# A change to a kernel

A Trainium2 kernel in Tile for eight cores. Each change is traced through the code before it is run; then its result is given, and at the end why.

## The inputs

From the reference program:

~~~python
kernel_name = 'mk_sandwich_d1_jaxref_r4_c8a413'
~~~

The reference program's inputs, by name, type and shape, before any split over the cores:

~~~text
L0_attn_X: bfloat16 [4, 1024, 256]
L0_attn_q1_w: bfloat16 [256, 256]
L0_attn_k1_w: bfloat16 [256, 256]
L0_attn_k2_w: bfloat16 [256, 256]
L0_attn_gw_w: bfloat16 [1, 16]
L0_attn_sw_w: bfloat16 [1, 16]
L0_attn_c_proj_w: bfloat16 [256, 256]
L0_ffn_wqkv: bfloat16 [2, 256, 1536]
L0_ffn_q_scale: bfloat16 [2, 64]
L0_ffn_k_scale: bfloat16 [2, 64]
L0_ffn_wo: bfloat16 [2, 512, 256]
L0_ffn_ln_g: bfloat16 [2, 256]
L0_ffn_ln_b: bfloat16 [2, 256]
L0_ffn_w1: bfloat16 [2, 256, 1364]
L0_ffn_b1: bfloat16 [2, 1364]
L0_ffn_w2: bfloat16 [2, 682, 256]
L0_ffn_b2: bfloat16 [2, 256]
~~~

## The kernel

This version passes the check below. Parts that the changes do not touch are left out, as marked.

~~~python
import contextlib
import ml_dtypes
import numpy as np
import concourse.bass as bass
from concourse import mybir
from concourse.replica_groups import get_cc_xor_peer_info
_DT = mybir.dt
BF = _DT.bfloat16
F32 = _DT.float32
ACTF = mybir.ActivationFunctionType
ALU = mybir.AluOpType
AX = mybir.AxisListType
POOL = mybir.EngineType.Pool
GROUPS = [list(range(8))]
BIG = -1.0e30
DBG = None
LNEXP = "natural_log_exp_and_others"
def input_shard_spec():
    return {
        "L0_attn_X": (("core_a", "core_b"), None, None),
        "L0_attn_q1_w": ("hbm", None),
        "L0_attn_k1_w": ("hbm", None),
        "L0_attn_k2_w": ("hbm", None),
    }
def _dbg(nc, name, ap):
    if DBG is not None:
        DBG(nc, name, ap)
class _Pack:
    def __init__(self):
        self.parts, self.off, self.n = [], {}, 0
    def add(self, name, arr):
        arr = np.asarray(arr, np.float32)
        a = np.zeros((128, arr.shape[1]), np.float32)
        a[: arr.shape[0]] = arr
        self.off[name] = (self.n, arr.shape[1])
        self.parts.append(a)
        self.n += arr.shape[1]
    def array(self):
        return np.concatenate(self.parts, axis=1)
def _tables():
    p = np.arange(128)
    eye = np.eye(128)
    A = _Pack()
    A.add("ident", eye)
    A.add("tri", p[:, None] <= p[None, :])
    blk = np.zeros((128, 8))
    blk[p, p // 16] = 1
    A.add("blk", blk)
    e_ = np.arange(128)
    A.add("rep16", (e_[:16, None] == p[None, :] % 16))
    r32 = e_[:32, None] == p[None, :] % 32
    A.add("repe", r32 & ((p[None, :] // 32) % 2 == 0))
    A.add("repo", r32 & ((p[None, :] // 32) % 2 == 1))
    A.ess = A.n
    A.add("cd", eye - 1.0 / 256)
    A.add("co", np.full((128, 128), -1.0 / 256))
    A.add("mean", np.full((128, 128), 1.0 / 256))
    A.add("ones", np.ones((128, 1)))
    ip = p % 32
    c = np.arange(160)
    ok = (c[None, :] >= ip[:, None]) & (c[None, :] <= ip[:, None] + 128)
    m = np.where(ok, 0.0, BIG)
    A.add("mask", np.concatenate([m, m], 1))
    A.add("bd32", (p[:, None] // 32) == (p[None, :] // 32))
    oh = np.zeros((128, 256))
    for q in range(2):
        for r in range(2):
            oh[64 * r + q, q * 128 : q * 128 + 128] = 1
    A.add("oneh", oh)
    bd = (p[:, None] // 16) == (p[None, :] // 16)
    A.add("bdm", bd)
    dn = np.where(p[None, :] >= p[:, None], 0.0, BIG)
    up = np.where(p[:, None] >= p[None, :], 0.0, BIG)
    A.add("maskT", np.concatenate([dn, up], 1))
    packs = []
    for hs in range(2):
        B = _Pack()
        d = 64
        half = np.arange(0, d, 2, dtype=np.float64)
        inv = 1.0 / 10000.0 ** (half / d)
        t = hs * 512 + np.arange(512, dtype=np.float64)
        fr = t[:, None] * inv[None, :]
        base = (half + 0.4 * d) / (1.4 * d)
        power = (t - 512) / 64.0
        sc = base[None, :] ** power[:, None]
        cos, sin = np.cos(fr), np.sin(fr)
        for nm, a in (
            ("cq", cos * sc * 8.0),
            ("sq", sin * sc * 8.0),
            ("ck", cos / sc),
            ("sk", sin / sc),
        ):
            sg = np.where((p // 32) % 2 == 0, -1.0, 1.0)[:, None] if nm[0] == "s" else 1.0
            B.add(nm, np.tile(a.T, (4, 1)) * sg)
        j = 32 * (p // 32)[:, None] - 128 + c[None, :]
        m0 = np.where((j < 0) & (hs == 0), BIG, m)
        m0 = np.concatenate([m0, m0], 1)
        B.add("mask0", m0)
        B.add("maskT0", np.concatenate([dn, up if hs else np.full((128, 128), BIG)], 1))
        packs.append(B)
    C = []
    for hs in range(2):
        f = np.zeros((128, 8), np.float32)
        even = ((p // 16) % 2 == 0).astype(np.float32)
        f[:, 0] = even
        f[:, 1] = 1 - even
        f[:, 2] = -0.25 * even
        f[:, 3] = -0.25 * (1 - even)
        f[:, 4] = hs
        f[:, 5] = 1e-5
        f[:, 6] = 1e-37
        C.append(f)
    return A, packs, np.stack(C)
def kernel(tc, ins, outs):
    nc = tc.nc
    V, S, G, T = nc.vector, nc.scalar, nc.gpsimd, nc.tensor
    out = outs[0]
    A, BP, CF = _tables()
    bf = ml_dtypes.bfloat16
    ta = nc.inline_tensor(A.array().astype(bf), name="tab_a")
    tb = nc.inline_tensor(np.stack([b.array() for b in BP]).astype(bf), name="tab_b")
    tf = nc.inline_tensor(CF, name="tab_f")
    trif = nc.inline_tensor(
        np.concatenate(
            [(np.arange(128)[:, None] <= np.arange(128)[None, :]), np.ones((128, 128))], 1
        ).astype(np.float32),
        name="tab_trif",
    )
    hs = nc.sync.partition_id() % 2
    hsv = nc.vector.partition_id() % 2
    hsa = nc.scalar.partition_id() % 2
    with (
        tc.sbuf_pool(name="const", bufs=1) as cp,
        tc.sbuf_pool(name="wts", bufs=1) as wp,
        tc.sbuf_pool(name="work", bufs=2) as wk,
        tc.psum_pool(name="psum", bufs=2) as pp,
    ):
        S.preload_act_table_set(LNEXP)
        def ps(tag, shape=(128, 512), dt=F32, bufs=2):
            return pp.tile(list(shape), dt, name=f"ps_{tag}", tag=tag, bufs=bufs)
        s1_cm = tc.sbuf_pool(name="s1", bufs=1)
        s1 = s1_cm.__enter__()
        X = ins["L0_attn_X"]
        xp = s1.tile([128, 8, 256], BF, name="xp")
        ca = cp.tile([128, A.n], BF, name="ca")
        cf = cp.tile([128, 8], F32, name="cf")
        tr = cp.tile([128, 256], F32, name="tr")
        for g in range(4):
            nc.sync.dma_start(
                out=xp[:, g * 2 : g * 2 + 2, :],
                in_=X[0, g * 256 : g * 256 + 256, :].rearrange("(c p) f -> p c f", p=128),
            )
        nc.scalar.dma_start(out=cf[:], in_=tf[bass.ds(hsa, 1), :, :].rearrange("a p f -> (a p) f"))
        nc.sync.dma_start(out=ca[:, 0 : A.ess], in_=ta[:, 0 : A.ess])
        def K(name, rows=128):
            o, n = A.off[name]
            return ca[0:rows, o : o + n]
        def warm(ap, n=1):
            for _ in range(n):
                T.matmul(ap, K("ident"), ca[:, 0:512], start=True, stop=True, skip_group_check=True)
        wn = {}
        for i, nm in enumerate(("q1", "k1", "k2")):
            w = wp.tile([128, 256], BF, name=f"{nm}n")
            for hf in range(2):
                off = (hs * 128) if hf == 0 else ((1 - hs) * 128)
                nc.sync.dma_start(out=w[:, hf * 128 : hf * 128 + 128], in_=ins[f"L0_attn_{nm}_w"][:, bass.ds(off, 128)])
            wn[nm] = w
        gs = wp.tile([16, 2], BF, name="gs")
        with nc.allow_non_contiguous_dma(reason="tiny"):
            for i, nm in enumerate(("gw", "sw")):
                nc.sync.dma_start(out=gs[:, i : i + 1], in_=ins[f"L0_attn_{nm}_w"][0:1, :].rearrange("a e -> e a"))
        nc.sync.dma_start(out=tr[:], in_=trif[:, :])
        nc.sync.dma_start(out=ca[:, A.ess :], in_=ta[:, A.ess :])
        scl = wp.tile([32, 2, 2, 2], BF, name="scl")
        with nc.allow_non_contiguous_dma(reason="per-partition columns"):
            for i, nm in enumerate(("q_scale", "k_scale")):
                for l in range(2):
                    nc.sync.dma_start(out=scl[:, i, l, :], in_=ins[f"L0_ffn_{nm}"][l].rearrange("(h p) -> p h", p=32))
        cpn = wp.tile([128, 2, 256], BF, name="cpn")
        for hf in range(2):
            off = (hs * 128) if hf == 0 else ((1 - hs) * 128)
            nc.sync.dma_start(
                out=cpn[:, :, hf * 128 : hf * 128 + 128],
                in_=ins["L0_attn_c_proj_w"][:, bass.ds(off, 128)].rearrange("(m p) f -> p m f", p=128),
            )
        cb = cp.tile([128, BP[0].n], BF, name="cb")
        nc.sync.dma_start(out=cb[:], in_=tb[bass.ds(hs, 1), :, :].rearrange("a p f -> (a p) f"))
        def KB(name):
            o, n = BP[0].off[name]
            return cb[:, o : o + n]
        xr = cp.tile([128, 4, 256], BF, name="xr")
        nc.sync.dma_start(out=xr[:], in_=X[0, bass.ds(hs * 512, 512), :].rearrange("(c p) f -> p c f", p=128))
        oth = cp.tile([128, 512], BF, name="oth")
        hx = [cp.tile([128, 16], BF, name=f"hx{l}") for l in range(2)]
        hp = [cp.tile([128, 16], BF, name=f"hp{l}") for l in range(2)]
        vr = [cp.tile([128, 8, 65], BF, name=f"vr{l}") for l in range(2)]
        kTs = [cp.tile([128, 4, 640], BF, name=f"kT{l}") for l in range(2)]
        fin = [cp.tile([128, 8, 256], BF, name=f"fin{c}") for c in range(4)]
        shared = [oth[:]] + [t[:] for t in hx + hp + vr + fin] + [t[:, i, 0:128] for t in kTs for i in range(4)]
        with tc.collective(replica_groups=GROUPS, shared_outs=shared, sems=11) as cc:
            sem_o, sem_hx0, sem_hx1, sem_hp0, sem_hp1, sem_kv0, sem_kv1 = cc.sems[:7]
            sem_hx, sem_hp, sem_kv = (sem_hx0, sem_hx1), (sem_hp0, sem_hp1), (sem_kv0, sem_kv1)
            sem_f = cc.sems[7:]
            def pair_send(pieces, sem):
                for arm in tc.SwitchCoreId([POOL], n=512):
                    pi = get_cc_xor_peer_info(arm.logical, 1, node_id_4=arm.node_id_4)
                    for dst, src_of in pieces:
                        cc.remote_dma(
                            dst,
                            src_of(arm.logical % 2),
                            remote_sem=sem,
                            pid=pi.peer_pid,
                            routing_id=pi.peer_routing_id,
                            dma_engine_mask=0xFFFF,
                        )
            def pair_recv(dst, sem):
                cc.wait_inc(sem, 16, acquire=[dst])
            def rstd_of(var_ap, shape, name):
                ln = wk.tile(shape, F32, name=f"{name}_ln")
                S.activation(ln[:], var_ap, ACTF.Ln, bias=cf[:, 5:6])
                rs = wk.tile(shape, F32, name=f"{name}_rs")
                S.activation(rs[:], ln[:], ACTF.Exp, scale=-0.5)
                return rs
            xn = s1.tile([128, 8, 256], BF, name="xn")
            xnT = s1.tile([128, 2, 1024], BF, name="xnT")
            for g in range(2):
                mv = wk.tile([128, 4, 2], F32, name="mv0")
                for i in range(4):
                    c = g * 4 + i
                    st = wk.tile([128, 6], F32, name="st0")
                    V.bn_stats(st[:], xp[:, c, :])
                    V.bn_aggr(mv[:, i, :], st[:])
                rs = rstd_of(mv[:, :, 1], [128, 4], "r0")
                nm = wk.tile([128, 4], F32, name="nm0")
                V.scalar_tensor_tensor(nm[:], mv[:, :, 0], -1.0, rs[:], ALU.mult, ALU.mult)
                for i in range(4):
                    c = g * 4 + i
                    V.tensor_scalar(
                        xn[:, c, 0:128], xp[:, c, bass.ds(hsv * 128, 128)], mv[:, i, 0:1], rs[:, i : i + 1], ALU.subtract, ALU.mult
                    )
                    S.activation(
                        xn[:, c, 128:256], xp[:, c, bass.ds((1 - hsa) * 128, 128)], ACTF.Identity, bias=nm[:, i : i + 1], scale=rs[:, i : i + 1]
                    )
                for k in range(2):
                    tp = ps("a", (128, 512), BF)
                    for i in range(4):
                        T.transpose(tp[:, i * 128 : i * 128 + 128], xn[:, g * 4 + i, k * 128 : k * 128 + 128], K("ident"))
                    S.activation(xnT[:, k, g * 512 : g * 512 + 512], tp[:], ACTF.Copy)
            xsh = s1.tile([128, 8, 128], BF, name="xsh")
            G.memset(xsh[:, 7, :], 0.0)
            nc.sync.dma_start(out=xsh[0:127, :, :], in_=xn[1:128, :, 0:128])
            nc.sync.dma_start(out=xsh[127:128, 0:7, :], in_=xn[0:1, 1:8, 0:128])
            W = []
            for l in range(2):
                d = {}
                src = ins["L0_ffn_wqkv"][l].rearrange("(k p) f -> p k f", p=128)
                stg = s1.tile([128, 2, 1024], BF, name=f"stg{l}")
                nc.sync.dma_start(out=stg[:], in_=src[:, :, 0:1024])
                d["wv"] = wp.tile([128, 2, 512], BF, name=f"wv{l}")
                nc.sync.dma_start(out=d["wv"][:], in_=src[:, :, 1024:1536])
                d["wqk"] = wp.tile([128, 2, 4, 2, 128], BF, name=f"wqk{l}")
                d["stg"] = stg
                d["wo"] = wp.tile([128, 4, 256], BF, name=f"wo{l}")
                nc.sync.dma_start(out=d["wo"][:], in_=ins["L0_ffn_wo"][l].rearrange("(k p) f -> p k f", p=128))
                d["w1"] = wp.tile([128, 2, 1364], BF, name=f"w1{l}")
                nc.sync.dma_start(out=d["w1"][:], in_=ins["L0_ffn_w1"][l].rearrange("(k p) f -> p k f", p=128))
                d["w2"] = wp.tile([128, 6, 256], BF, name=f"w2{l}")
                nc.sync.dma_start(out=d["w2"][:, 0:5, :], in_=ins["L0_ffn_w2"][l, 0:640, :].rearrange("(k p) f -> p k f", p=128))
                nc.sync.dma_start(out=d["w2"][0:42, 5, :], in_=ins["L0_ffn_w2"][l, 640:682, :])
                d["b1"] = wp.tile([128, 2, 6], BF, name=f"b1{l}")
                with nc.allow_non_contiguous_dma(reason="per-partition columns"):
                    for z in range(2):
                        b1 = ins["L0_ffn_b1"][l, z * 682 : z * 682 + 682]
                        nc.sync.dma_start(out=d["b1"][:, z, 0:5], in_=b1[0:640].rearrange("(i p) -> p i", p=128))
                        nc.sync.dma_start(out=d["b1"][0:42, z, 5:6], in_=b1[640:682].rearrange("(i p) -> p i", p=42))
                W.append(d)
            cols = wp.tile([128, 3, 2, 2], BF, name="cols")
            with nc.allow_non_contiguous_dma(reason="per-partition columns"):
                for i, nm in enumerate(("ln_g", "ln_b", "b2")):
                    for l in range(2):
                        nc.sync.dma_start(out=cols[:, i, l, :], in_=ins[f"L0_ffn_{nm}"][l].rearrange("(k p) -> p k", p=128))
            colsf = wp.tile([128, 3, 2, 2], F32, name="colsf")
            G.tensor_copy(colsf[:], cols[:])
            wT = {}
            for nm in ("q1", "k1", "k2"):
                tp = ps("a", (128, 512), BF)
                for k in range(2):
                    T.transpose(tp[:, k * 128 : k * 128 + 128], wn[nm][:, k * 128 : k * 128 + 128], K("ident"))
                w = wp.tile([128, 2, 128], BF, name=f"{nm}T")
                S.activation(w[:].rearrange("p k f -> p (k f)"), tp[:, 0:256], ACTF.Copy)
                wT[nm] = w
            cpT = wp.tile([128, 2, 256], BF, name="cpT")
            tp = ps("a", (128, 512), BF)
            for k in range(2):
                for m in range(2):
                    T.transpose(
                        tp[:, k * 256 + m * 128 : k * 256 + m * 128 + 128], cpn[:, m, k * 128 : k * 128 + 128], K("ident")
                    )
            S.activation(cpT[:].rearrange("p k f -> p (k f)"), tp[:], ACTF.Copy)
            gsf = wp.tile([128, 2], F32, name="gsf")
            gsp = ps("o", (128, 2))
            T.matmul(gsp[:], K("rep16", 16), gs[:], start=True, stop=True)
            V.tensor_copy(gsf[:], gsp[:])
            gwb = wp.tile([128, 8], BF, name="gwb")
            V.tensor_scalar(gwb[:], K("blk"), gsf[:, 0:1], None, ALU.mult)
            swb = wp.tile([128, 8], BF, name="swb")
            V.tensor_scalar(swb[:], K("blk"), gsf[:, 1:2], None, ALU.mult)
            kkp = ps("a", (128, 16))
            for k in range(2):
                T.matmul(kkp[:, k * 8 : k * 8 + 8], wn["k1"][:, k * 128 : k * 128 + 128], swb[:], start=True, stop=True)
            kk = wp.tile([128, 16], BF, name="kk")
            V.tensor_copy(kk[:], kkp[:])
            gp = pp.tile([128, 8, 16], F32, name="gp", tag="s", bufs=1)
            for c in range(8):
                T.matmul(gp[:, c, 0:8], xnT[:, 0, c * 128 : c * 128 + 128], gwb[:], start=True, stop=True)
                for k in range(2):
                    T.matmul(
                        gp[:, c, 8:16], xnT[:, k, c * 128 : c * 128 + 128], kk[:, k * 8 : k * 8 + 8], start=(k == 0), stop=(k == 1)
                    )
            ge = s1.tile([128, 8, 16], F32, name="ge")
            V.tensor_scalar(ge[:], gp[:], -80.0, None, ALU.max)
            S.activation(ge[:], ge[:], ACTF.Exp, scale=-1.0)
            V.tensor_scalar(ge[:], ge[:], 1.0, None, ALU.add)
            sg = s1.tile([128, 8, 16], F32, name="sg")
            V.reciprocal(sg[:], ge[:])
            Rg = s1.tile([128, 8, 8], F32, name="Rg")
            V.tensor_tensor(Rg[:], gp[:, :, 8:16], sg[:, :, 8:16], ALU.mult)
            lg = s1.tile([128, 8, 8], F32, name="lg")
            V.tensor_scalar(lg[:], sg[:, :, 0:8], 1e-6, None, ALU.max)
            S.activation(lg[:], lg[:], ACTF.Ln)
            cs = pp.tile([128, 8, 8], F32, name="cs", tag="t", bufs=1)
            T.matmul(cs[:], tr[:, 0:128], lg[:], start=True, stop=False, skip_group_check=True)
            for j in range(7):
                T.matmul(
                    cs[:, j + 1 : 8, :],
                    tr[:, 128:256],
                    lg[:, j : j + 1, :].to_broadcast([128, 7 - j, 8]),
                    start=False,
                    stop=(j == 6),
                    skip_group_check=True,
                )
            Gc = s1.tile([128, 8, 8], F32, name="Gc")
            V.tensor_scalar(Gc[:], cs[:], -30.0, 30.0, ALU.max, ALU.min)
            gc_exp = S.activation(Gc[:], Gc[:], ACTF.Exp)
            V.tensor_scalar(Gc[:], Gc[:], 1e-6, None, ALU.add)
            RG = s1.tile([128, 8, 8], F32, name="RG")
            V.reciprocal(RG[:], Gc[:])
            V.tensor_tensor(RG[:], RG[:], Rg[:], ALU.mult)
            Vs = s1.tile([128, 8, 128], BF, name="Vs")
            for g in range(2):
                gsl = slice(g * 4, g * 4 + 4)
                V.tensor_tensor(
                    Vs[:, gsl, :].rearrange("p c (h e) -> p c h e", h=8),
                    xn[:, gsl, 0:128].rearrange("p c (h e) -> p c h e", h=8),
                    RG[:, gsl, :].unsqueeze(3).to_broadcast([128, 4, 8, 16]),
                    ALU.mult,
                )
            QT = s1.tile([128, 2, 1024], BF, name="QT")
            QmT = s1.tile([128, 2, 1024], BF, name="QmT")
            Qf = s1.tile([128, 2, 1024], BF, name="Qf")
            KT = s1.tile([128, 1024], BF, name="KT")
            K2T = s1.tile([128, 1024], BF, name="K2T")
            Kt = s1.tile([128, 8, 128], BF, name="Kt")
            K2t = s1.tile([128, 8, 128], BF, name="K2t")
            for g in range(2):
                sl = slice(g * 512, g * 512 + 512)
                pq = ps("o", (128, 512))
                for k in range(2):
                    T.matmul(pq[:], wT["q1"][:, k, :], xnT[:, k, sl], start=(k == 0), stop=(k == 1))
                S.activation(Qf[:, 0, sl], pq[:], ACTF.Copy)
                V.scalar_tensor_tensor(Qf[:, 1, sl], Qf[:, 0, sl], 0.02, Qf[:, 0, sl], ALU.mult, ALU.min)
                for i, dst in enumerate((QT, QmT)):
                    for e in range(2):
                        V.tensor_scalar(dst[:, e, sl], Qf[:, i, sl], cf[:, e : e + 1], None, ALU.mult)
                pk = ps("a")
                for k in range(2):
                    T.matmul(pk[:], wT["k1"][:, k, :], xnT[:, k, sl], start=(k == 0), stop=(k == 1))
                S.activation(KT[:, sl], pk[:], ACTF.Copy)
                pt = ps("a")
                for i in range(4):
                    for k in range(2):
                        T.matmul(
                            pt[:, i * 128 : i * 128 + 128],
                            xnT[:, k, (g * 4 + i) * 128 : (g * 4 + i) * 128 + 128],
                            wT["k1"][:, k, :],
                            start=(k == 0),
                            stop=(k == 1),
                        )
                S.activation(Kt[:, g * 4 : g * 4 + 4, :], pt[:].rearrange("p (c f) -> p c f", c=4), ACTF.Copy)
            s2 = 0.02 / 16.0
            for g in range(2):
# ... lines 392 to 430 left out
            def scores(kT, qT, c2, name):
                sm = [None] * 4
                sps = [pp.tile([128, 2, 2, 2, 128], F32, name="sp2", tag=tg, bufs=1) for tg in ("s", "t")]
# ... lines 434 to 445 left out
                for r in range(4):
                    sp = sps[r // 2][:, r % 2]
                    m = s1.tile([128, 2, 2, 128], BF, name="sm", tag=f"sm{r}", bufs=7)
                    cnt[0] += 1
                    if cnt[0] % 8 in (0, 3, 5):
# ... lines 451 to 455 left out
                        )
                    else:
                        S.activation(m[:], sp, ACTF.Copy)
                        G.affine_select(
# ... lines 460 to 469 left out
            def attend(op, c, i, qf, st, sm, vt):
                if c > 0:
                    T.matmul(op[:, i, :], Qf[:, qf, c * 128 : c * 128 + 128], st[:, c, :], start=True, stop=False, skip_group_check=True)
                for h in range(8):
                    T.matmul(
                        op[:, i, 16 * h : 16 * h + 16],
                        sm[h // 2][:, c % 2, h % 2, :],
                        vt[:, c, 16 * h : 16 * h + 16],
                        start=(c == 0 and h == 0),
                        stop=(h == 7),
                        skip_group_check=True,
                    )
            st1, st2 = (s1.tile([128, 8, 128], BF, name=f"st{i}") for i in (1, 2))
# ... lines 483 to 486 left out
            O1 = s1.tile([128, 8, 128], BF, name="O1")
            E = s1.tile([128, 8, 128], BF, name="E")
# ... lines 489 to 501 left out
            O2 = s1.tile([128, 8, 128], BF, name="O2")
            oT = cp.tile([128, 1024], BF, name="oT")
            for g in range(2):
# ... lines 505 to 515 left out
                for i in range(4):
                    n = 127 if i == 3 else 128
                    T.matmul(
                        tp[:, i * 128 + 1 : i * 128 + 1 + n], O2[:, g * 4 + i, :], K("ident")[:, 0:n], start=False, stop=True, skip_group_check=True
# ... lines 520 to 531 left out
            scf = wp.tile([128, 2, 2, 2], F32, name="scf")
# ... lines 533 to 538 left out
            scn = wp.tile([128, 2, 2], F32, name="scn")
# ... lines 540 to 542 left out
            def rotary_tables(l):
                tab = tpool[l].tile([128, 4, 2, 512], BF, name=f"tab{l}")
                for i, nm in enumerate(("cq", "sq", "ck", "sk")):
                    for hf in range(2):
                        sc = scn[:, i // 2, l : l + 1] if (i % 2 == 1 and hf == 0) else scf[:, i // 2, l, hf : hf + 1]
                        V.tensor_scalar(tab[:, i, hf, :], KB(nm), sc, None, ALU.mult)
                tabs[l] = tab
            rotary_tables(0)
            own = cp.tile([128, 512], BF, name="own")
            V.tensor_copy(own[:], oT[:, bass.ds(hsv * 512, 512)])
            pair_send([(oth[:], lambda h: oT[:, (1 - h) * 512 : (1 - h) * 512 + 512])], sem_o)
            def scale_w1(eng, l):
                for k in range(2):
                    eng.tensor_scalar(W[l]["w1"][:, k, :], W[l]["w1"][:, k, :], colsf[:, 0, l, k : k + 1], None, ALU.mult)
            for l in range(2):
                d = W[l]
                bp = ps("o", (128, 2, 6))
                for z in range(2):
                    for i in range(6):
                        n = 42 if i == 5 else 128
                        o = z * 682 + i * 128
                        for k in range(2):
                            T.matmul(bp[0:n, z, i : i + 1], d["w1"][:, k, o : o + n], cols[:, 1, l, k : k + 1], start=(k == 0), stop=(k == 1))
                bc = wp.tile([128, 2, 6], F32, name=f"bc{l}")
# ... lines 567 to 578 left out
            xT = cp.tile([128, 2, 513], BF, name="xT0")
            x1 = cp.tile([128, 4, 256], F32, name="x1")
            def halo_send(xt, rcv, sem):
                pair_send([(rcv[:], lambda h: xt[:, 1, 497:513])], sem)
            def halo_recv(xt, rcv, sem):
                pair_recv(rcv[:], sem)
                V.tensor_scalar(xt[:, 1, 0:1], rcv[:, 15:16], cf[:, 4:5], None, ALU.mult)
            def ln_rows(src, name):
                st = wk.tile([128, 6], F32, name=f"{name}_st")
                V.bn_stats(st[:], src)
                mv = wk.tile([128, 2], F32, name=f"{name}_mv")
                V.bn_aggr(mv[:], st[:])
                rs = rstd_of(mv[:, 1:2], [128, 1], name)
                return mv, rs
            def ln2(srcs, name):
                mv = wk.tile([128, 2, 2], F32, name=f"{name}_mv")
                for j, src in enumerate(srcs):
                    st = wk.tile([128, 6], F32, name=f"{name}_st")
                    V.bn_stats(st[:], src)
                    V.bn_aggr(mv[:, j, :], st[:])
                return mv, rstd_of(mv[:, :, 1], [128, 2], name)
            yps = {}
            for h2 in (1, 0):
                yp = ps("a", (128, 2, 256))
                for c in (2 * h2 + 1, 2 * h2):
                    for k, src in enumerate((own, oth)):
                        T.matmul(yp[:, c % 2, :], src[:, c * 128 : c * 128 + 128], cpT[:, k, :], start=(k == 0), stop=(k == 1))
                yps[h2] = yp
            for h2 in (1, 0):
                yp = yps[h2]
                mv, rs = ln2([yp[:, c % 2, :] for c in (0, 1)], "l1")
                for j in range(2):
                    c = 2 * h2 + j
                    yn = wk.tile([128, 256], F32, name="yn")
# ... lines 613 to 616 left out
                for j in range(2):
                    c = 2 * h2 + j
                    f0 = wk.tile([128, 256], BF, name="f0")
# ... lines 620 to 628 left out
            for w in range(4):
                for p in range(2):
                    t = ff.tile([128, 128], BF, name=f"m4_{w}{p}")
# ... lines 632 to 634 left out
            for l in range(2):
                vs = [ff.tile([128, 8, 65], BF, name=f"v{l}_{w}")[:] for w in range(4)]
# ... lines 637 to 640 left out
            for l in range(2):
# ... lines 642 to 644 left out
                qT = ff.tile([128, 4, 512], BF, name=f"qT{l}")
                xpT = ff.tile([128, 2, 513], BF, name=f"xp{l}")
                def vw(w):
                    return vr[l][:] if w < 0 else vts[l][w]
                def qkv(bt):
                    t0 = bt * 256
                    hcols = (slice(1 + t0, 257 + t0), slice(t0, t0 + 256))
                    raws, rots, rrs = [], [], []
                    for x in range(2):
                        raw = fw.tile([128, 4, 256], BF, name="raw")
                        ss = ps("o", (128, 2, 256))
                        for hf in range(2):
# ... lines 657 to 660 left out
                            sq = fw.tile([128, 2, 256], BF, name=f"sq{hf}", tag=f"sq{hf}")
# ... lines 662 to 668 left out
                        lns = fw.tile([128, 2, 256], F32, name="lns")
                        rr = fw.tile([128, 2, 256], BF, name=f"rr{x}")
                        with tc.issue_after(behind.ins) if behind is not None else contextlib.nullcontext():
                            S.activation(lns[:], ss[:], ACTF.Ln, bias=cf[:, 6:7])
                            S.activation(rr[:], lns[:], ACTF.Exp, scale=-0.5)
                        raws.append(raw)
                        rrs.append(rr)
                        tA = fw.tile([128, 4, 256], BF, name="tA")
                        tB = fw.tile([128, 4, 256], BF, name="tB")
# ... lines 678 to 690 left out
                        )
                        dst = qT[:, :, t0 : t0 + 256] if x == 0 else kT[:, :, 128 + t0 : 384 + t0]
                        V.tensor_copy(dst, tB[:])
                        for s_ in range(4):
                            ab = s_ % 2
                            o_ = s_ + 1 - 2 * ab
                            nc.sync.dma_start(
                                out=dst[32 * o_ : 32 * o_ + 32, 2 * ab : 2 * ab + 2, :], in_=tB[32 * s_ : 32 * s_ + 32, 2 - 2 * ab : 4 - 2 * ab, :]
                            )
# ... lines 700 to 705 left out
                def scores_max(w, p):
                    sp = pp.tile([128, 2, 512], F32, name="sp", tag="s", bufs=1)
                    mk = K("mask") if w else KB("mask0")
                    for rr_ in range(2):
                        T.matmul(sp[:, rr_, 0:320], K("ident"), mk, start=True, stop=False, skip_group_check=True)
# ... lines 711 to 734 left out
                    mT = fw.tile([128, 128], BF, name="mT", bufs=3)
                    V.tensor_copy(mT[:], tp[:])
                    mTs[w, p] = mT
                def probs(w, p):
                    mT = mTs[w, p]
                    st = pp.tile([128, 2, 2, 2, 128], F32, name="st", tag="t", bufs=1)
                    mk = K("maskT") if w else KB("maskT0")
                    for rr_ in range(2):
                        T.matmul(
# ... lines 744 to 776 left out
                    pt = fw.tile([128, 4, 2, 128], BF, name="pt", bufs=3)
                    pts[w, p] = pt
                    return S.activation(pt[:], st[:].rearrange("p r q c f -> p (r q) c f"), ACTF.Exp)
                def values(w, p):
                    pt = pts[w, p]
                    av = ps("o", (128, 2, 2, 65))
                    for q in range(2):
                        for rr_ in range(2):
                            h = 4 * q + 2 * rr_ + p
                            for cp_ in range(2):
                                T.matmul(
                                    av[:, q, rr_, :], pt[:, rr_ * 2 + q, cp_, :], vw(w - cp_)[:, h, :], start=(cp_ == 0), stop=(cp_ == 1), skip_group_check=True
                                )
                    rc = fw.tile([128, 2, 2], F32, name="rc")
                    V.reciprocal(rc[:], av[:, :, :, 64])
                    if p == 0:
                        ots[w] = fw.tile([128, 4, 128], BF, name="ob")
                    ob = ots[w]
                    V.tensor_tensor(
                        ob[:].rearrange("p (q r) (z f) -> p q r z f", q=2, z=2)[:, :, :, p, :],
                        av[:, :, :, 0:64],
                        rc[:].unsqueeze(3).to_broadcast([128, 2, 2, 64]),
                        ALU.mult,
                    )
                    if p == 1:
                        tp = ps("o", (128, 4, 128), BF)
                        for t in range(4):
                            T.transpose(tp[:, t, :], ob[:, t, :], K("ident"))
                        ot = fw.tile([128, 4, 128], BF, name="ot")
                        S.activation(ot[:], tp[:], ACTF.Copy)
                        wp_ = ps("a", (128, 2, 128))
                        for m in range(2):
                            for t in range(4):
                                T.matmul(
                                    wp_[:, m, :], d["wo"][:, t, m * 128 : m * 128 + 128], ot[:, t, :], start=(t == 0), stop=(t == 3), skip_group_check=True
                                )
                        sl = slice(1 + w * 128, 129 + w * 128)
                        V.tensor_tensor(xpT[:, :, sl], wp_[:], xT[:, :, sl], ALU.add)
                        if w == 3:
                            halo_send(xpT, hp[l], sem_hp[l])
                xN = ff.tile([128, 2, 513], BF, name=f"xn{l}")
                hns = {}
                ln_last = [None]
                split = 255 if l == 0 else 256
                spans = {0: (0, split), 1: (split, 512 - split)}
                hgs, yps2, hid = {}, {}, [None]
                def pair(N, tag="a"):
                    if N <= 256:
                        t = ps(tag, (128, 2, 256))
                        return [t[:, m, 0:N] for m in range(2)], [(t[:, :, 0:N], slice(0, 2))]
                    ts = [ps(tag, (128, 512)) for _ in range(2)]
                    return [t[:, 0:N] for t in ts], [(t[:, 0:N].unsqueeze(1), slice(m, m + 1)) for m, t in enumerate(ts)]
                def norm(hb):
                    if hb == 0:
                        halo_recv(xpT, hp[l], sem_hp[l])
                    t0, N = spans[hb]
                    hc = (xpT[:, 0, 1 + t0 : 1 + t0 + N], xpT[:, 1, t0 : t0 + N])
                    ms, parts = pair(N)
                    for m in range(2):
                        for k in range(2):
                            T.matmul(ms[m], K("cd") if k == m else K("co"), hc[k], start=(k == 0), stop=(k == 1), skip_group_check=True)
                    sq = fw.tile([128, 2, 257], BF, name="lsq", tag="sq0")
                    for ap, sl in parts:
                        S.activation(sq[:, sl, 0:N], ap, ACTF.Square)
                    vp = ps("o", (128, 512))
                    for m in range(2):
                        T.matmul(vp[:, 0:N], K("mean"), sq[:, m, 0:N], start=(m == 0), stop=(m == 1))
                    lnv = fw.tile([128, 257], F32, name="lnv")
                    S.activation(lnv[:, 0:N], vp[:, 0:N], ACTF.Ln, bias=cf[:, 5:6])
                    ln_last[0] = S.activation(lnv[:, 0:N], lnv[:, 0:N], ACTF.Exp, scale=-0.5)
                    hn = fw.tile([128, 2, 257], BF, name="hn")
                    for ap, sl in parts:
                        V.tensor_tensor(hn[:, sl, 0:N], ap, lnv[:, 0:N].unsqueeze(1).to_broadcast([128, sl.stop - sl.start, N]), ALU.mult)
                    hns[hb] = hn
                def hidden(hb, i):
                    t0, N = spans[hb]
                    hn = hns[hb]
                    if i == 0:
                        hgs[hb] = fw.tile([128, 6, 257], BF, name="hg")
                    hg = hgs[hb]
                    n = 42 if i == 5 else 128
                    j = (6 * (1 - hb) + i) % 3
                    if j == 2:
                        ag = [ps("o", (128, 512)) for _ in range(2)]
                    else:
                        ag2 = pp.tile([128, 2, 512], F32, name="ag", tag=("s", "t")[j], bufs=1)
                        ag = [ag2[:, z] for z in range(2)]
                    if hb == 1 and i == 3:
                        warm(ag[0], 3)
                        warm(ag[1], 3)
                    for z in (1, 0):
                        o = z * 682 + i * 128
                        for k in range(2):
                            T.matmul(ag[z][0:n, 0:N], d["w1"][:, k, o : o + n], hn[:, k, 0:N], start=(k == 0), stop=(k == 1), skip_group_check=True)
                    gg = fw.tile([128, 257], BF, name="gg")
                    act = S.activation(gg[0:n, 0:N], ag[1][0:n, 0:N], ACTF.Gelu, bias=d["bc"][0:n, 6 + i : 7 + i])
                    hid[0] = V.scalar_tensor_tensor(hg[0:n, i, 0:N], ag[0][0:n, 0:N], d["bc"][0:n, i : i + 1], gg[0:n, 0:N], ALU.add, ALU.mult)
                    return act
                def project(hb, i):
                    t0, N = spans[hb]
                    if i == 0:
                        yps2[hb] = pair(N)
                    ms, parts = yps2[hb]
                    n = 42 if i == 5 else 128
                    for m in range(2):
                        T.matmul(
                            ms[m], d["w2"][0:n, i, m * 128 : m * 128 + 128], hgs[hb][0:n, i, 0:N], start=(i == 0 and (m == 0 or N > 256)), stop=(i == 5), skip_group_check=True
                        )
                    if i == 5:
                        for m in range(2):
                            V.scalar_tensor_tensor(
                                xN[:, m, 1 + t0 : 1 + t0 + N], ms[m], colsf[:, 2, l, m : m + 1], xpT[:, m, 1 + t0 : 1 + t0 + N], ALU.add, ALU.add
                            )
                units = [(w, p) for w in (3, 2, 1, 0) for p in range(2)]
                halo_recv(xT, hx[l], sem_hx[l])
                qkv(1)
                qkv(0)
                for _ in range(8):
                    warm(ps("a")[:])
                pair_send(
                    [(kT[:, t, 0:128], lambda h, t=t: kT[:, t, 512:640]) for t in range(4)] + [(vr[l][:], lambda h: vts[l][3])], sem_kv[l]
                )
                with tc.issue_after(behind.ins) if behind is not None else contextlib.nullcontext():
                    scores_max(*units[0])
                    scores_max(*units[1])
                    probs(*units[0])
                    for i in range(len(units)):
                        if i == 2:
                            cc.wait_inc(sem_kv[l], 80, acquire=[kT[:, t, 0:128] for t in range(4)] + [vr[l][:]])
                        if i + 2 < len(units):
                            scores_max(*units[i + 2])
                        if i + 1 < len(units):
                            last_exp = probs(*units[i + 1])
                        values(*units[i])
                        if i == 5:
                            norm(1)
                _dbg(nc, f"xp{l}", xpT[:, :, 1:513])
                with tc.issue_after(last_exp.ins):
                    for i in range(3):
                        act = hidden(1, i)
                with tc.issue_after(act.ins):
                    pre = S.preload_act_table_set(LNEXP)
                    with tc.issue_after(pre.ins):
                        norm(0)
                with tc.issue_after(ln_last[0].ins):
                    for i in range(3):
                        project(1, i)
                        hidden(1, i + 3)
                    for i in range(3):
                        hidden(0, i)
                        project(1, i + 3)
                    if l == 0:
                        halo_send(xN, hx[1], sem_hx[1])
                        with tc.issue_after(hid[0].ins):
                            rotary_tables(1)
                            scale_w1(V, 1)
                    for i in range(3):
                        act = hidden(0, i + 3)
                        project(0, i)
                behind = tc.keep_in_program_order(S.preload_act_table_set(LNEXP))
                for i in range(3):
                    project(0, i + 3)
                xT = xN
                _dbg(nc, f"xN{l}", xT[:, :, 1:513])
            with tc.issue_after(behind.ins):
                for h2 in (1, 0):
                    tp = ps("a", (128, 2, 2, 128), BF)
                    for j in (1, 0):
                        c = 2 * h2 + j
                        for k in range(2):
                            T.transpose(tp[:, j, k, :], xT[:, k, 1 + c * 128 : 129 + c * 128], K("ident"))
                    tpf = tp[:].rearrange("p j k f -> p j (k f)")
                    mv, rs = ln2([tpf[:, j, :] for j in range(2)], "l3")
                    for j in (1, 0):
                        c = 2 * h2 + j
                        yn = wk.tile([128, 256], F32, name="yn")
                        V.tensor_scalar(yn[:], tpf[:, j, :], mv[:, j, 0:1], rs[:, j : j + 1], ALU.subtract, ALU.mult)
                        oc = wk.tile([128, 256], BF, name="oc", bufs=4)
                        V.tensor_tensor(oc[:], yn[:], x1[:, c, :], ALU.add)
                        cc.remote_dma_broadcast_einops(fin[c][:], oc[:], remote_sem=sem_f[c], repeat="R p f -> S p R f")
                for c in (3, 2, 1, 0):
                    cc.wait_inc(sem_f[c], 16, acquire=[fin[c][:]])
                    ov = out[:, :, :].rearrange("b (h c p) f -> c p (b h) f", h=2, p=128)
                    nc.sync.dma_start(out=ov[c], in_=fin[c][:])
            fw_cm.__exit__(None, None, None)
            ff_cm.__exit__(None, None, None)
~~~

## The check

Each version is built for the chip and then run in the instruction-level simulator with its race detector on. The run must end, and the outputs must be finite and agree with the reference within bounds. A version can fail by a data race, a semaphore race, a deadlock, NaN or inf, wrong values, a read of memory that it has not written, or a refusal by the build. The simulator fills memory that was never written with NaN and refuses most reads of bytes that still belong to an earlier tile. Tile gives a tile its slot at its first write; tiles of one tag take their slots in the order in which the code first writes them, while other ready work may be reordered; a deadlock over slots is found when the kernel is built. The race detector takes semaphore waits and drains, with what follows from them, as order. Queue order serves between TensorE's matmuls and transposes, except in the row-tile case below; on another engine it does not order a compute instruction's write after an earlier compute instruction's read, whatever the distance. It also counts as data races, when nothing orders them, two engines on one PSUM bank and 32-partition quadrant, reads included; two matmuls from different row tiles of one tiling mode into one bank and quadrant; and two Pool instructions in which different Q7 cores both read or both write the same 16 partitions, the cores being counted from each operand's start partition. A wait on an engine's compute instruction covers its earlier compute instructions. Most reads of SBUF or PSUM bytes last written under another tensor's name are refused, padding included.

## Change 1, to the kernel above

~~~diff
--- before.py
+++ after.py
@@ -195,7 +195,7 @@
         hp = [cp.tile([128, 16], BF, name=f"hp{l}") for l in range(2)]
         vr = [cp.tile([128, 8, 65], BF, name=f"vr{l}") for l in range(2)]
         kTs = [cp.tile([128, 4, 640], BF, name=f"kT{l}") for l in range(2)]
-        fin = [cp.tile([128, 8, 256], BF, name=f"fin{c}") for c in range(4)]
+        fin = [cp.tile([128, 7, 256], BF, name=f"fin{c}") for c in range(4)]
         shared = [oth[:]] + [t[:] for t in hx + hp + vr + fin] + [t[:, i, 0:128] for t in kTs for i in range(4)]
         with tc.collective(replica_groups=GROUPS, shared_outs=shared, sems=11) as cc:
             sem_o, sem_hx0, sem_hx1, sem_hp0, sem_hp1, sem_kv0, sem_kv1 = cc.sems[:7]
@@ -213,6 +213,25 @@
                             routing_id=pi.peer_routing_id,
                             dma_engine_mask=0xFFFF,
                         )
+            def root_send(c, src):
+                for arm in tc.SwitchCoreId([POOL], n=512):
+                    rank = arm.logical % 8
+                    if rank:
+                        pi = get_cc_xor_peer_info(arm.logical, rank, node_id_4=arm.node_id_4)
+                        cc.remote_dma(
+                            fin[c][:, rank - 1, :],
+                            src[:],
+                            remote_sem=sem_f[c],
+                            pid=pi.peer_pid,
+                            routing_id=pi.peer_routing_id,
+                            dma_engine_mask=pi.peer_dma_mask,
+                        )
+                    else:
+                        masks = [
+                            get_cc_xor_peer_info(arm.logical ^ x, x, node_id_4=arm.node_id_4).peer_dma_mask for x in range(1, 8)
+                        ]
+                        cc.wait_inc(sem_f[c], sum(m.bit_count() for m in masks), acquire=[fin[c][:]])
+            ocs = {}
             def pair_recv(dst, sem):
                 cc.wait_inc(sem, 16, acquire=[dst])
             def rstd_of(var_ap, shape, name):
@@ -953,10 +972,11 @@
                         V.tensor_scalar(yn[:], tpf[:, j, :], mv[:, j, 0:1], rs[:, j : j + 1], ALU.subtract, ALU.mult)
                         oc = wk.tile([128, 256], BF, name="oc", bufs=4)
                         V.tensor_tensor(oc[:], yn[:], x1[:, c, :], ALU.add)
-                        cc.remote_dma_broadcast_einops(fin[c][:], oc[:], remote_sem=sem_f[c], repeat="R p f -> S p R f")
+                        ocs[c] = oc
+                        root_send(c, oc)
+                ov = out[:, :, :].rearrange("b (h c p) f -> c p (b h) f", h=2, p=128)
                 for c in (3, 2, 1, 0):
-                    cc.wait_inc(sem_f[c], 16, acquire=[fin[c][:]])
-                    ov = out[:, :, :].rearrange("b (h c p) f -> c p (b h) f", h=2, p=128)
-                    nc.sync.dma_start(out=ov[c], in_=fin[c][:])
+                    nc.scalar.dma_start(out=ov[c][:, 0, :], in_=ocs[c][:])
+                    nc.sync.dma_start(out=ov[c][:, 1:8, :], in_=fin[c][:])
             fw_cm.__exit__(None, None, None)
             ff_cm.__exit__(None, None, None)
~~~

### Trace

1. The hunks, in order.
 - `fin` shrinks from `[128, 8, 256]` to `[128, 7, 256]` BF, four tiles in `cp`. `shared` takes the new shape.
 - New `root_send(c, src)`: a POOL switch by core. Arms with `rank` 1 to 7 send `src` into `fin[c][:, rank - 1, :]` under `sem_f[c]`. The rank 0 arm waits on `sem_f[c]` and acquires `fin[c]`. `ocs` is a dict.
 - The tail replaces the broadcast and the unconditional `cc.wait_inc(sem_f[c], 16, ...)` with `root_send`. It then issues two output DMAs per `c`: a scalar one from `ocs[c]` to row 0, and a sync one from `fin[c]` to rows 1:8.

2. Space. Each `fin` tile falls from 8*256*2 = 4096 to 7*256*2 = 3584 bytes per partition. Nothing grows: `oc` keeps `bufs=4`, and `ocs` only holds references.

3. Are indices and shapes consistent? Rank 1 writes `fin[c][:, 0, :]`, rank 4 writes index 3, and rank 7 writes index 6, the last of seven. Source `oc` is [128, 256] and the destination slice is [128, 256]. The view `"b (h c p) f -> c p (b h) f"` gives eight `(b h)` rows for each `c`. `ov[c][:, 1:8, :]` is [128, 7, 256] and takes rank 1 at row 1 through rank 7 at row 7. On rank 0, `ov[c][:, 0, :]` takes its own `oc`. The order equals the old `R` order, so rank 0's result has the right layout.

4. Is the peer right? For rank 1, logical XOR 1 is rank 0. For rank 5, 5 XOR 5 is 0, and for rank 7, 7 XOR 7 is 0. Every send therefore lands on the root of its group of eight, and none lands on any other core.

5. Does the root's wait count match? Rank x sends with the mask of `get_cc_xor_peer_info(logical, x)`. The root evaluates `get_cc_xor_peer_info(arm.logical ^ x, x, ...)` with the same node argument, so it reads the same seven masks. Increment per send: `pair_send` uses 0xFFFF, which has 16 bits, with `pair_recv` waiting for 16. The key/value exchange has four kT pieces plus `vr`, five sends, and waits for 80 = 5*16. One increment per mask bit fits both, and the sum of `bit_count()` over seven masks follows the same rule. Only the full total meets the wait, so a partial set of senders cannot release it. Each `c` has its own semaphore from `cc.sems[7:]`, four of them, and each is waited for once. No other increment can stand in.

6. Can the Pool wait deadlock? Root calls run for c = 3, 2, 1, 0. In the root arm Pool waits for seven peers' chunk c. Those peers need from the root's pair only the earlier exchanges: `oth`, the halos and the key/value pieces. The root's final `oc` depends through `xT` and `xN` on its own layer work. The `hp` send to core 1 follows `values` at w = 3, whose result feeds the root's `xpT` and then its `xN`. The switch names `oc` as source, which stands after that. Peers wait for nothing from the root after their last send. No cycle shows.

7. Lifetime of `oc`. Four tiles are written for c = 3, 2, 1, 0 under tag `oc` with `bufs=4`, so no slot is reused within the tail. Both the remote read and the scalar DMA are reads. The scalar DMA runs from SBUF to DRAM, which is legal on HWDGE by the Trainium skill's page "DMA: Bandwidth & Descriptors", and no dtype differs between `oc` and `fin`. The two DMAs write disjoint rows of `ov[c]`, row 0 and rows 1 to 7, so they need no order between them.

8. Who writes `fin` before it is read, core by core? On rank 0, seven remote writes cover indices 0 to 6, and the acquire in the rank 0 arm stands before the sync DMA. That closes the root.
 On rank 1 the arm executes only `cc.remote_dma(fin[c][:, rank - 1, :], ...)`. Step 4 places its destination in the root's memory, not in rank 1's. No other line writes `fin`: its remaining uses are the declaration, `shared`, and the output read. The old broadcast, which filled every core's `fin`, is removed.

9. Is the read guarded by core? The closing loop is plain Python: `for c in (3, 2, 1, 0)` with `nc.sync.dma_start(out=ov[c][:, 1:8, :], in_=fin[c][:])`. It stands outside the switch, so ranks 1 to 7 issue it too. For c = 3 on rank 4 it reads 3584 bytes in each of 128 partitions that nothing on that core, and no peer, has written. The same holds for c = 2, 1, 0 and for all seven non-root ranks. It depends on no schedule. `fin` is in `cp` with `bufs=1`, and no printed line gives it a memset or earlier content under its own name. Declaring it in `shared_outs` names it as a landing place; no printed line stores bytes there.

10. Consequence for the outputs. If that read were let through, non-root cores would put fill NaN in rows 1 to 7 of `out`, and rank r would put its own chunk in row 0, where rank 0's belongs. Whether those cores' outputs are compared is not printed. The form of the change suggests that only the root's copy is meant to count. Comparing the root alone would leave steps 3 and 5 as the decisive ones and they hold. The read of unwritten memory is itself listed as a failure, and it precedes the output comparison.

11. Left-out lines in `scores`, `states`, `qkv`, `scores_max` and `probs` are untouched, and they use none of the changed names.

12. Weighing. Count, peers, indices, order and space close for the root. The certain finding is the unguarded `in_=fin[c][:]` on seven cores whose `fin` has no writer. It would be met first as a read of never-written memory. The doubt left is whether a plain DMA of such bytes is noticed on cores other than the root. The forecast is a failure by an unwritten read.

Verdict before the run: it reads memory that it has not written, or goes out of bounds (chance of passing: 40 in 100).

### Result

The version read memory that it had not written, or went out of bounds.

~~~text
concourse.bass_interp.WorkerFailure: Worker process crashed during simulation: 2 (exit code 1)
Worker 2 raised RuntimeError: Attempt to read data for sbuf tensor fin3_164 (id: 30) accessed memory that's uninitialized
~~~

## Trying a fix

Steps 8 and 9 found it. Worker 2 is a core other than the root, and `fin3_164` is `fin[3]`, the first tile read by the closing loop over `(3, 2, 1, 0)`. The unguarded sync DMA with `in_=fin[c][:]` needs to run only on rank 0, where all seven slices arrive; the same line serves all four chunks.

~~~diff
--- before.py
+++ after.py
@@ -232,4 +232,6 @@
                         ]
                         cc.wait_inc(sem_f[c], sum(m.bit_count() for m in masks), acquire=[fin[c][:]])
+                        nc.gpsimd.dma_start(out=ov[c][:, 1:8, :], in_=fin[c][:])
+            ov = out[:, :, :].rearrange("b (h c p) f -> c p (b h) f", h=2, p=128)
             ocs = {}
             def pair_recv(dst, sem):
@@ -975,8 +977,6 @@
                         ocs[c] = oc
                         root_send(c, oc)
-                ov = out[:, :, :].rearrange("b (h c p) f -> c p (b h) f", h=2, p=128)
                 for c in (3, 2, 1, 0):
                     nc.scalar.dma_start(out=ov[c][:, 0, :], in_=ocs[c][:])
-                    nc.sync.dma_start(out=ov[c][:, 1:8, :], in_=fin[c][:])
             fw_cm.__exit__(None, None, None)
             ff_cm.__exit__(None, None, None)
~~~

Only the rank 0 arm now reads `fin[c]`, and its DMA waits for that arm's announced count, so the unwritten read is gone on seven cores. Pool may be held there, but the peers need nothing later from the root. The main risk was hidden by the crash: if every core's output is compared, ranks 1 to 7 leave rows 1 to 7 unwritten and would fail. The masks' increment counts are also untested. Chance of passing: 52 in 100.

The patched version passed the check.

The run confirms that no core now reads an unwritten `fin[c]`, and that the check accepts ranks 1 to 7 leaving rows 1 to 7 of `out` unwritten; the patched version was not run on a chip. The patch cures the fault. It gives up the sync queue for the root's large copy, and Pool may be held by it. The scalar DMA to row 0 stays unguarded: on other ranks it stores their own chunk there.

## Why change 1 failed

The check refuses a plain DMA's read of never-written SBUF bytes, and a met wait does not make bytes written. The `cc.wait_inc` in the root arm moves no data, and the join pads the other arms up to its count. Before the change, the broadcast filled `fin` on all eight cores, and each core's own wait for 16 acquired it.

On a chip (not run) those cores would copy stale SBUF bytes to their own `out`. By the code the root's data is untouched, so likely only the checker objects.

The trace in hindsight. Steps 8 and 9 decided it, and their numbers recount: 7*256*2 = 3584 bytes, and seven ranks without a writer.

Step 6 is false in "in the root arm Pool waits for seven peers' chunk c": `cc.wait_inc` executes nothing by default and holds no engine; later accesses to `fin[c]` on that core wait. Its conclusion of no cycle stands. In the patched version the Pool queue may be held, by the DMA that reads `fin[c]`, and the run still ended.

The doubt in step 12, whether a plain DMA of such bytes is noticed off the root, is settled by worker 2's error. Step 10's guess that only the root's copy counts is supported by the patched version, whose other cores leave rows 1 to 7 unwritten. Step 8's "No other line writes `fin`" and step 11 speak for the left-out lines too; worker 2's error bears out that none of them fills all of `fin3` there.

To carry over. When an all-core broadcast becomes a send to one root, check on each other core who writes the receive buffer before any line outside the per-core switch reads it.
